# Image-text fusion block: patch embedding, selective scan, attention, MLP and experts

A Trainium2 kernel in raw Bass, and a series of changes to it. Each change is traced through the code, then its result is given.

The kernel handles 32 samples as eight groups of four, 564 tokens a group, cut into five token tiles. Each engine runs its own program in one block: `sp` moves data, the tensor engine does matmuls and transposes into the eight PSUM banks of `P`, the scalar engine evaluates the activations, the vector engine runs the scan and many evacuations, and Pool handles normalisation scales, row broadcasts and accumulation. Group 0 is peeled, and a `Fori` loop covers groups 1 to 7, in which the experts of the preceding group overlap the scan of the current one. All ordering between engines is by hand: a `Signal` counts a fixed number of increments per group, and `at(g, k)` gives the value to wait for. `Chain` does the same for dependent instructions on one engine.

## The inputs

The reference program's inputs, by name, type and shape:

~~~text
x: float32 [32, 3, 128, 128]
txt: float32 [32, 77, 192]
L0_tok_conv_w: float32 [192, 3, 16, 16]
L0_tok_conv_b: float32 [192]
L0_tok_pos_table: float32 [1024, 192]
L0_attn_w_norm1: float32 [192]
L0_attn_W_in: float32 [384, 192]
L0_attn_W_gate: float32 [384, 192]
L0_attn_W_xproj: float32 [128, 384]
L0_attn_W_dt: float32 [384, 96]
L0_attn_b_dt: float32 [384]
L0_attn_A_log: float32 [384, 16]
L0_attn_D_skip: float32 [384]
L0_attn_W_out: float32 [192, 384]
L0_attn_w_ffn_norm: float32 [192]
L0_attn_W_up: float32 [512, 192]
L0_attn_W_gate_ffn: float32 [512, 192]
L0_attn_W_down: float32 [192, 512]
L0_ffn_ln1_g: float32 [192]
L0_ffn_ln1_b: float32 [192]
L0_ffn_in_w: float32 [576, 192]
L0_ffn_in_b: float32 [576]
L0_ffn_out_w: float32 [192, 192]
L0_ffn_out_b: float32 [192]
L0_ffn_mlp_w1: float32 [192, 768]
L0_ffn_mlp_b1: float32 [768]
L0_ffn_mlp_w2: float32 [768, 192]
L0_ffn_mlp_b2: float32 [192]
L0_ffn_ln2_g: float32 [192]
L0_ffn_ln2_b: float32 [192]
L0_ffn_gate_w: float32 [4, 192]
L0_ffn_gate_b: float32 [4]
L0_ffn_exp_w1: float32 [4, 192, 768]
L0_ffn_exp_b1: float32 [4, 768]
L0_ffn_exp_w2: float32 [4, 768, 192]
L0_ffn_exp_b2: float32 [4, 192]
~~~

## The kernel

This version passes the check below. Parts that the changes do not touch are left out, as marked.

~~~python
import concourse.bass as bass
from concourse import mybir
from contextlib import ExitStack
ALU = mybir.AluOpType
ACT = mybir.ActivationFunctionType
AX = mybir.AxisListType
F32 = mybir.dt.float32
B, C_IN, IMG, PATCH = 32, 3, 128, 16
SIDE = IMG // PATCH
NP, NTXT = SIDE * SIDE, 77
L = NP + NTXT
E = 192
E1 = E - 128
KC = C_IN * PATCH * PATCH // 128
GB = 4
G = B // GB
N = GB * L
CH = N // 2
TILES = [(t, min(128, N - t)) for t in range(0, N, 128)]
NT = len(TILES)
DI, S, R = 384, 16, 96
MD = DI // 128
HF = 512
MF = HF // 128
H, HD = 12, E // 12
HP = 32
MH = H * HP // 128
HID, NEXP = 768, 4
MM = HID // 128
LH = [(0, 71), (71, 70)]
VW = HD + 1
LP = L + 1
NPAD = GB * LP
STEPS = S * MD
BURST = 6
NB = STEPS // BURST
NABAR, NRING, NBC, NROW = 7, 4, 2, 4
SPC = 30.0
VEC = {}
# ... lines 40 to 42 left out
VW_ALL = sum(w for _, w in VEC.values())
WEIGHTS = {"cw": (KC, E), "win": (2, DI), "wgate": (2, DI), "wxp": (MD, 128), "wdt": (1, DI), "wout": (MD, E),
           "wgf": (2, HF), "wup": (2, HF), "wdn": (MF, E), "wq": (2, MH * 128), "wk": (2, MH * 128),
           "wv": (2, E), "wo": (2, E), "mw1": (2, HID), "mw2": (MM, E), "gw": (2, NEXP),
           "ew1": (NEXP * 2, HID), "ew2": (NEXP * MM, E)}
ORDER = ["cw", "win", "wgate", "wxp", "wdt", "wout", "wgf", "wup", "wdn", "wq", "wk", "wv", "wo",
         "mw1", "mw2", "gw", "ew1", "ew2"]
class Signal:
    def __init__(self, sem, per):
        self.sem, self.per = sem, per
    def at(self, g, k=None):
        return g * self.per + (self.per if k is None else k)
class Chain:
    def __init__(self, signal, eng):
        self.signal, self.eng, self.k, self.g = signal, eng, 0, 0
    def begin(self, g):
        self.g, self.k = g, 0
    def link(self, ins):
        self.k += 1
        ins.then_inc(self.signal.sem, 1)
        self.eng.wait_ge(self.signal.sem, self.signal.at(self.g, self.k))
    def end(self):
        assert self.k == self.signal.per, self.k
def early_fusion_program(nc, dram, out):
    with ExitStack() as ctx:
        def sb(name, *shape):
            return ctx.enter_context(nc.sbuf_tensor(name, list(shape), F32))
        def signal(name, per):
            return Signal(ctx.enter_context(nc.semaphore(name)), per)
        W = {n: sb("w_" + n, 128, *WEIGHTS[n]) for n in ORDER}
        vec = sb("vec", 128, VW_ALL)
        ident = sb("ident", 128, 128)
        posb = sb("posb", 128, E)
        mb2 = sb("mb2", 128, E)
        eb2 = sb("eb2", NEXP, E)
# ... lines 78 to 101 left out
        def cut(n, width):
            nonlocal o
            v = region[:, o:o + n * width].rearrange("p (a b) -> p a b", a=n)
            o += n * width
            return v
# ... lines 107 to 124 left out
        def tanh_of(u):
            return th[:, u % 2, :]
        def ctxr(q):
            return cv[:, q, :]
        P = ctx.enter_context(nc.psum_tensor("P", [128, 8, 512], F32))
        def V(name, i=0, rows=128):
            return vec[0:rows, VEC[name][0] + i:VEC[name][0] + i + 1]
        s_w = signal("weights_in", 0)
        s_c = signal("constants_in", 0)
        s_setup = signal("setup_done", 0)
        s_past = {n: signal("past_wait_" + n, 0) for n in ("pe", "dve", "pool")}
        s_negA = signal("negA_ready", 0)
        s_xp = signal("patches_in", 16)
        s_txt = signal("text_in", 16)
        s_place = signal("patches_placed", 64)
        s_row = [signal(f"rows_in_{r}", 32 * S // NROW) for r in range(NROW)]
        s_out = signal("out_written", 16 * NT)
        s_conv, e_conv = signal("conv_done", 2), signal("conv_evac", 2)
        s_norm = signal("normalised", 4 * NT)
        s_tr, e_tr = signal("transposed", 10), signal("transposed_evac", 20)
        s_mv, s_sc = signal("moments", 4), signal("scales", 4)
        s_zg, s_tanh, e_z = signal("z_gate_done", 6), signal("z_tanh", 6), signal("z_evac", 6)
        s_xpj, e_xpj = signal("xproj_done", 2), signal("xproj_evac", 2)
        s_dtp, s_dtc, s_sp, e_dt = signal("dt_done", 6), signal("dt_clamped", 6), signal("softplus_log", 6), signal("dt_evac", 6)
        s_acc0 = signal("acc_init", MD)
        s_rst = signal("scan_reset", 1)
        s_bc = signal("bc_broadcast", S)
        s_ab = signal("abar_ready", STEPS)
        s_bx, s_h, s_hc = signal("bx", STEPS), signal("h", STEPS), signal("hc", STEPS)
        s_add = signal("y_added", STEPS)
        s_wo, e_wo = signal("wout_done", NT), signal("wout_evac", NT)
        s_gu, s_tg, e_gu = signal("gate_up_done", 8), signal("ffn_tanh", 8), signal("gate_up_evac", 8)
# ... lines 157 to 176 left out
        SETUP = 13
        def hold(eng, name):
            eng.sem_inc(s_past[name].sem, 1)
        def padded(view):
            return view.rearrange("p (b l) -> p b l", b=GB)[:, :, 1:LP]
        def tok(view):
            return view.rearrange("p (b l) -> p b l", b=GB)
        block = ctx.enter_context(nc.Block())
        @block.sync
        def _(sp):
            for n in ORDER:
                sp.dma_start(W[n][:], dram[n]).then_inc(s_w.sem, 16)
            for dst, n in ((vec, "vec"), (posb, "pos"), (cv[:, 0, :], "cb"), (mb2, "mb2"), (eb2, "eb2"),
                           (ident, "ident"), (earlier, "earlier")):
                sp.dma_start(dst[:] if dst is not None else dst, dram[n]).then_inc(s_c.sem, 16)
            def group(g, first):
                if not first:
                    sp.wait_ge(s_conv.sem, s_conv.at(g - 1))
                sp.dma_start(xp[:], dram["patches"][g, :, :, :]).then_inc(s_xp.sem, 16)
                if not first:
                    sp.wait_ge(s_h1x.sem, s_h1x.at(g - 1))
                sp.dma_start(h0[:], dram["txt"][g, :, :, :]).then_inc(s_txt.sem, 16)
                sp.wait_ge(s_txt.sem, s_txt.at(g))
                sp.wait_ge(e_conv.sem, e_conv.at(g))
                for b in range(GB):
                    t, r = divmod(b * L, 128)
                    sp.dma_start(h0[r:r + NP, t, :], cv[NP * (b % 2):NP * (b % 2) + NP, b // 2, :]
                                 ).then_inc(s_place.sem, 16)
                sp.wait_ge(e_xpj.sem, e_xpj.at(g))
                for s in range(S):
                    if s >= NROW:
                        sp.wait_ge(s_bc.sem, s_bc.at(g, s - NROW + 1))
                    elif not first:
                        sp.wait_ge(s_bc.sem, s_bc.at(g - 1))
                    row = brows[32 * (s % NROW):32 * (s % NROW) + 1, :]
                    sp.dma_start(row[:, 0:N], xd[R + s:R + s + 1, :]).then_inc(s_row[s % NROW].sem, 16)
                    sp.dma_start(row[:, N:2 * N], xd[R + S + s:R + S + s + 1, :]).then_inc(s_row[s % NROW].sem, 16)
                if not first:
                    store(g - 1)
            def store(g):
                for t, (t0, rows) in enumerate(TILES):
                    sp.wait_ge(e_e2.sem, e_e2.at(g, (NEXP - 1) * NT + t + 1))
                    sp.dma_start(out[g, t0:t0 + rows, :], acc2[0:rows, t, :]).then_inc(s_out.sem, 16)
            group(0, True)
            with sp.Fori(1, G) as g:
                group(g, False)
            store(G - 1)
            sp.wait_ge(s_out.sem, s_out.at(G - 1))
        @block.tensor
        def _(pe):
            def mm(*a, **k):
                return nc.tensor.matmul(*a, **k)
            def transposes(g, k):
                for t, (t0, rows) in enumerate(TILES):
                    if k != 3:
                        pe.wait_ge(s_norm.sem, s_norm.at(g, min(k, 3) * NT + t + 1))
                    src = xa if k == 3 else hn
                    hold(pe, "pe")
                    bank0 = P[:, 0, t0:t0 + rows] if t < 4 else P[:, 2, 0:rows]
                    bank1 = P[0:E1, 1, t0:t0 + rows] if t < 4 else P[0:E1, 2, 64:64 + rows]
                    nc.tensor.transpose(bank0, src[0:rows, t, 0:128], ident[0:rows, 0:rows])
                    last = nc.tensor.transpose(bank1, src[0:rows, t, 128:E], ident[0:rows, 0:rows])
                    if t in (3, 4):
                        last.then_inc(s_tr.sem, 1)
            def to_tokens(g, k, lhs, rhs, ready, done, freed, ks):
                for t, (t0, rows) in enumerate(TILES):
                    if t >= 4:
                        pe.wait_ge(freed.sem, freed.at(g, t - 3))
                    for j, (kt, kr) in enumerate(ks):
                        last = mm(P[0:rows, t % 4, 0:E], lhs[0:kr, kt, t0:t0 + rows], rhs[0:kr, kt, :],
                                  start=(j == 0), stop=(j == len(ks) - 1))
                    last.then_inc(done.sem, 1)
            def k2(bank, w, m, c, src=None, k1=E1):
                src = hT if src is None else src
                mm(bank, w[:, 0, 128 * m:128 * m + 128], src[:, 0, CH * c:CH * c + CH], start=True, stop=False)
                return mm(bank, w[0:k1, 1, 128 * m:128 * m + 128], src[0:k1, 1, CH * c:CH * c + CH],
                          start=False, stop=True)
            def front_a(g, first):
                pe.wait_ge(s_xp.sem, s_xp.at(g))
                if not first:
                    pe.wait_ge(e_b2.sem, e_b2.at(g - 1))
                for t in range(2):
                    for kt in range(KC):
                        last = mm(P[:, t, 0:E], xp[:, kt, 128 * t:128 * t + 128], W["cw"][:, kt, :],
                                  start=(kt == 0), stop=(kt == KC - 1))
                    last.then_inc(s_conv.sem, 1)
                pe.wait_ge(e_conv.sem, e_conv.at(g))
                transposes(g, 0)
                pe.wait_ge(e_tr.sem, e_tr.at(g, 4))
                for u in range(2 * MD):
                    m, c = divmod(u, 2)
# ... lines 268 to 272 left out
                for c in range(2):
                    for kt in range(MD):
                        last = mm(P[:, c, 0:CH], W["wxp"][:, kt, :], zu[:, kt, CH * c:CH * c + CH],
                                  start=(kt == 0), stop=(kt == MD - 1))
                    last.then_inc(s_xpj.sem, 1)
                pe.wait_ge(e_xpj.sem, e_xpj.at(g))
                for u in range(2 * MD):
# ... lines 280 to 282 left out
            def experts(g):
                for j in range(48):
                    e, r = divmod(j, 12)
                    m, c = divmod(r, 2)
                    if j >= BURST:
                        pe.wait_ge(e_e1.sem, e_e1.at(g, j - BURST + 1))
                    k2(P[:, j % BURST, 0:CH], W["ew1"][:, 2 * e:2 * e + 2, :], m, c, xmT).then_inc(s_e1.sem, 1)
                    if r == 5 and e >= 1:
                        expert_out(g, e - 1)
                expert_out(g, NEXP - 1)
            def expert_out(g, e):
                pe.wait_ge(e_e1.sem, e_e1.at(g, 12 * e + 12))
                for t, (t0, rows) in enumerate(TILES):
                    n = e * NT + t
                    if n >= 2:
                        pe.wait_ge(e_e2.sem, e_e2.at(g, n - 1))
                    for kt in range(MM):
                        last = mm(P[0:rows, 6 + n % 2, 0:E], ge[:, kt, t0:t0 + rows],
                                  W["ew2"][:, e * MM + kt, :], start=(kt == 0), stop=(kt == MM - 1))
                    last.then_inc(s_e2.sem, 1)
            def scores(g, b):
                for i in range(4):
                    q, hg = divmod(i, 2)
                    x = score_unit(b, 0, i)
                    free_unit(g, x)
                    q0, qr = LH[q]
                    for h in unit_heads(hg):
                        p0 = HP * (h % 4)
                        col = (h // 4) * L
                        last = mm(P[0:qr, 2 * (x % 3) + h % 2, col:col + L],
                                  qT[p0:p0 + HP, h // 4, b * L + q0:b * L + q0 + qr],
                                  kT[p0:p0 + HP, h // 4, b * L:b * L + L], start=True, stop=True)
                    last.then_inc(s_S.sem, 1)
            def unit_heads(hg):
                return [4 * c + 2 * hg + a for c in range(MH) for a in range(2)]
            def score_unit(b, kind, i):
                return 8 * b + 4 * kind + i
            def free_unit(g, x):
                if x >= 3:
                    b, r = divmod(x - 3, 8)
                    if r < 4:
                        pe.wait_ge(e_S.sem, e_S.at(g, 4 * b + r + 1))
                    else:
                        pe.wait_ge(e_S2.sem, e_S2.at(g, 4 * b + r - 4 + 1))
            def scores_t(g, b):
                for i in range(4):
                    kh, hg = divmod(i, 2)
                    x = score_unit(b, 1, i)
                    free_unit(g, x)
                    k0, kr = LH[kh]
                    for h in unit_heads(hg):
                        p0 = HP * (h % 4)
                        col = (h // 4) * L
                        last = mm(P[0:kr, 2 * (x % 3) + h % 2, col:col + L],
                                  kT[p0:p0 + HP, h // 4, b * L + k0:b * L + k0 + kr],
                                  qa[p0:p0 + HP, h // 4, b * L:b * L + L], start=True, stop=True)
                    last.then_inc(s_S2.sem, 1)
            def attention(g):
                pe.wait_ge(e_qk.sem, e_qk.at(g))
                pe.wait_ge(e_v.sem, e_v.at(g))
                scores(g, 0)
                for b in range(GB):
                    pe.wait_ge(e_S.sem, e_S.at(g, 4 * b + 4))
                    if b:
                        pe.wait_ge(e_cT.sem, e_cT.at(g, 2 * b))
                    for q, (q0, qr) in enumerate(LH):
                        for m in range(MH):
                            last = nc.tensor.transpose(P[:, 6, m * L + q0:m * L + q0 + qr],
                                                       negm[0:qr, q, 128 * m:128 * m + 128], ident[0:qr, 0:qr])
                    last.then_inc(s_nm.sem, 1)
                    pe.wait_ge(e_nm.sem, e_nm.at(g, b + 1))
                    scores_t(g, b)
                    if b + 1 < GB:
                        scores(g, b + 1)
                    if b:
                        pe.wait_ge(e_cx.sem, e_cx.at(g, 2 * b))
                    pe.wait_ge(e_S2.sem, e_S2.at(g, 4 * b + 4))
                    for q, (q0, qr) in enumerate(LH):
                        for h in range(H):
                            for kh, (k0, kr) in enumerate(LH):
                                col = 256 * q + VW * h
                                last = mm(P[0:qr, 7, col:col + VW], pT[0:kr, kh * H + (h % 4) * MH + h // 4, q0:q0 + qr],
                                          vaug[0:kr, 2 * b + kh, VW * h:VW * h + VW],
                                          start=(kh == 0), stop=(kh == 1))
                    last.then_inc(s_cx.sem, 1)
                    pe.wait_ge(e_cx.sem, e_cx.at(g, 2 * b + 2))
                    for q, (q0, qr) in enumerate(LH):
                        nc.tensor.transpose(P[:, 6, q0:q0 + qr], ctxr(q)[0:qr, 0:128], ident[0:qr, 0:qr])
                        last = nc.tensor.transpose(P[0:E1, 6, 256 + q0:256 + q0 + qr], ctxr(q)[0:qr, 128:E],
                                                   ident[0:qr, 0:qr])
                    last.then_inc(s_cT.sem, 1)
            def front_b(g, moe_before):
                if moe_before:
                    pe.wait_ge(e_e2.sem, e_e2.at(g - 1))
                pe.wait_ge(s_add.sem, s_add.at(g))
                to_tokens(g, 0, acc, W["wout"], None, s_wo, e_wo, [(k, 128) for k in range(MD)])
                pe.wait_ge(e_wo.sem, e_wo.at(g))
                transposes(g, 1)
                pe.wait_ge(e_tr.sem, e_tr.at(g, 8))
                for u in range(2 * MF):
                    m, c = divmod(u, 2)
# ... lines 384 to 390 left out
                transposes(g, 2)
                pe.wait_ge(e_tr.sem, e_tr.at(g, 12))
                for u in range(4 * MH):
                    m, c = divmod(u % (2 * MH), 2)
                    if u >= 4:
                        pe.wait_ge(e_qk.sem, e_qk.at(g, u - 3))
                    k2(P[:, 4 + u % 4, 0:CH], W["wq"] if u < 2 * MH else W["wk"], m, c).then_inc(s_qk.sem, 1)
                for u in range(2 * GB):
                    b, kh = divmod(u, 2)
# ... lines 400 to 408 left out
                to_tokens(g, 0, hT, W["wo"], None, s_ow, e_ow, [(0, 128), (1, E1 + 1)])
                pe.wait_ge(e_ow.sem, e_ow.at(g))
                transposes(g, 3)
                pe.wait_ge(e_tr.sem, e_tr.at(g, 16))
                for u in range(2 * MM):
                    m, c = divmod(u, 2)
# ... lines 415 to 420 left out
                transposes(g, 4)
                pe.wait_ge(e_tr.sem, e_tr.at(g, 20))
                for t, (t0, rows) in enumerate(TILES):
                    mm(P[0:rows, 4, NEXP * t:NEXP * t + NEXP], xmT[:, 0, t0:t0 + rows], W["gw"][:, 0, :],
                       start=True, stop=False)
                    last = mm(P[0:rows, 4, NEXP * t:NEXP * t + NEXP], xmT[0:E1 + 1, 1, t0:t0 + rows],
                              W["gw"][0:E1 + 1, 1, :], start=False, stop=True)
                last.then_inc(s_lg.sem, 1)
                pe.wait_ge(s_cmb.sem, s_cmb.at(g))
                for t, (t0, rows) in enumerate(TILES):
                    dst = P[0:NEXP, 5, t0:t0 + rows] if t < 4 else P[0:NEXP, 6, 0:rows]
                    last = nc.tensor.transpose(dst, comb[0:rows, t, :], ident[0:rows, 0:rows])
                    if t in (3, 4):
                        last.then_inc(s_cbT.sem, 1)
                pe.wait_ge(e_cbT.sem, e_cbT.at(g))
                for t, (t0, rows) in enumerate(TILES):
                    if t >= 4:
                        pe.wait_ge(e_b2.sem, e_b2.at(g, t - 3))
                    mm(P[0:rows, t % 4, 0:E], combT[:, t0:t0 + rows], eb2[:, :], start=True,
                       stop=True).then_inc(s_b2.sem, 1)
            pe.wait_ge(s_w.sem, 16 * len(ORDER))
            pe.wait_ge(s_c.sem, 16 * 7)
            pe.wait_ge(s_setup.sem, SETUP)
            front_a(0, True)
            front_b(0, False)
            with pe.Fori(1, G) as g:
                front_a(g, False)
                pe.wait_ge(e_dt.sem, e_dt.at(g))
                experts(g - 1)
                front_b(g, True)
            pe.wait_ge(e_b2.sem, e_b2.at(G - 1))
            experts(G - 1)
        @block.scalar
        def _(act):
            chain = Chain(c_act, act)
            def A(out_, in_, func, **k):
                return nc.scalar.activation(out_, in_, func, **k)
            def evac_transposed(g, k, dst, scale, bias):
                parts = [(0, P[:, 0, 0:512], dst[:, 0, 0:512], 0, 128), (0, P[0:E1, 1, 0:512], dst[0:E1, 1, 0:512], 1, E1),
                         (1, P[:, 2, 0:N - 512], dst[:, 0, 512:N], 0, 128),
                         (1, P[0:E1, 2, 64:64 + N - 512], dst[0:E1, 1, 512:N], 1, E1)]
                for late, src, d, slab, rows in parts:
                    act.wait_ge(s_tr.sem, s_tr.at(g, 2 * k + 1 + late))
                    kw = {}
                    if scale:
                        kw["scale"] = V(scale, slab, rows)
                    if bias:
                        kw["bias"] = V(bias, slab, rows)
                    A(d, src, ACT.Identity, **kw).then_inc(e_tr.sem, 1)
            def front_a(g, first):
                chain.begin(g)
                evac_transposed(g, 0, hT, "w1n", None)
                for u in range(2 * MD):
                    m, c = divmod(u, 2)
                    act.wait_ge(s_zg.sem, s_zg.at(g, u + 1))
                    if u >= 2:
                        act.wait_ge(e_z.sem, e_z.at(g, u - 1))
                    A(tanh_of(u), P[:, 5 + 2 * (u % 2), 0:CH], ACT.Tanh, scale=0.5).then_inc(s_tanh.sem, 1)
                for c in range(2):
                    act.wait_ge(s_xpj.sem, s_xpj.at(g, c + 1))
                    A(xd[:, CH * c:CH * c + CH], P[:, c, 0:CH], ACT.Copy).then_inc(e_xpj.sem, 1)
                for u in range(2 * MD):
                    m, c = divmod(u, 2)
                    act.wait_ge(s_dtc.sem, s_dtc.at(g, u + 1))
                    chain.link(A(dt[:, m, CH * c:CH * c + CH], dt[:, m, CH * c:CH * c + CH], ACT.Exp))
                for u in range(2 * MD):
# ... lines 487 to 490 left out
            def decay(g, j, first):
                s, m = divmod(j, MD)
                if j < MD:
                    act.wait_ge(e_dt.sem, e_dt.at(g, 2 * m + 2))
                if j == 0:
                    act.wait_ge(s_rst.sem, s_rst.at(g))
                if j >= NABAR:
                    act.wait_ge(s_h.sem, s_h.at(g, j - NABAR + 1))
                A(padded(abar[:, j % NABAR, :]), tok(dt[:, m, :]), ACT.Exp,
                  scale=negA[:, m * S + s:m * S + s + 1]).then_inc(s_ab.sem, 1)
            def hidden(g, j):
                e, r = divmod(j, 12)
                m, c = divmod(r, 2)
                act.wait_ge(s_e1.sem, s_e1.at(g, j + 1))
                if e and r == 0:
                    act.wait_ge(s_e2.sem, s_e2.at(g, e * NT))
                if e == 0 and r == 0:
                    pass
                A(ge[:, m, CH * c:CH * c + CH], P[:, j % BURST, 0:CH], ACT.Gelu,
                  bias=V("eb1", e * MM + m)).then_inc(e_e1.sem, 1)
            def scan_and_experts(g, scan, ge_group):
                for k in range(NB):
                    if scan:
                        for j in range(BURST * k, BURST * k + BURST):
                            decay(g, j, False)
                    if ge_group is not None:
                        for j in range(BURST * k, BURST * k + BURST):
                            hidden(ge_group, j)
            def front_b(g):
                evac_transposed(g, 1, hT, "wfn", None)
                for u in range(2 * MF):
                    act.wait_ge(s_gu.sem, s_gu.at(g, u + 1))
                    if u >= 2:
                        act.wait_ge(e_gu.sem, e_gu.at(g, u - 1))
                    A(tanh_of(u), P[:, 4 + 2 * (u % 2), 0:CH], ACT.Tanh, scale=0.5).then_inc(s_tg.sem, 1)
                evac_transposed(g, 2, hT, "g1", "b1")
                for b in range(GB):
                    for i in range(4):
                        kh, hg = divmod(i, 2)
                        x = 8 * b + 4 + i
                        k0, kr = LH[kh]
                        act.wait_ge(s_S2.sem, s_S2.at(g, 4 * b + i + 1))
                        if b and i == 0:
                            act.wait_ge(s_cx.sem, s_cx.at(g, b))
                        dst = pT[0:kr, kh * H + 6 * hg:kh * H + 6 * hg + 6, :].rearrange("p (a c) l -> p a (c l)", a=2)
                        A(dst, P[0:kr, 2 * (x % 3):2 * (x % 3) + 2, 0:3 * L], ACT.Exp).then_inc(e_S2.sem, 1)
                evac_transposed(g, 3, hT, None, None)
                for u in range(2 * MM):
                    m, c = divmod(u, 2)
                    act.wait_ge(s_m1.sem, s_m1.at(g, u + 1))
                    A(g1[:, m, CH * c:CH * c + CH], P[:, 4 + u % 4, 0:CH], ACT.Gelu, bias=V("mb1", m)
                      ).then_inc(e_m1.sem, 1)
                evac_transposed(g, 4, xmT, "g2", "b2")
                act.wait_ge(s_mx.sem, s_mx.at(g))
                A(gs[:, 2, :], gs[:, 1, :], ACT.Exp).then_inc(s_ex.sem, 1)
# ... lines 546 to 558 left out
        def _(dve):
            chain = Chain(c_dve, dve)
            link = chain.link
            T = nc.vector
            def moments(src, g, k):
                for t, (t0, rows) in enumerate(TILES):
                    ins = T.bn_stats(stats[0:rows, t, :], src[0:rows, t, :])
                link(ins)
                hold(dve, "dve")
                for t, (t0, rows) in enumerate(TILES):
                    ins = T.bn_aggr(mv[0:rows, t, :], stats[0:rows, t, :])
                ins.then_inc(s_mv.sem, 1)
                dve.wait_ge(s_sc.sem, s_sc.at(g, k + 1))
            def scaled(dst, src, col, rows, t, centre=True):
                s = sm[0:rows, col, t:t + 1]
                if centre:
                    return T.tensor_scalar(dst[0:rows, t, :], src[0:rows, t, :], mv[0:rows, t, 0:1], s,
                                           ALU.subtract, ALU.mult)
                return T.tensor_scalar(dst[0:rows, t, :], src[0:rows, t, :], s, None, ALU.mult)
            def plus_psum(g, dst, src, done, evac):
                for t, (t0, rows) in enumerate(TILES):
                    dve.wait_ge(done.sem, done.at(g, t + 1))
                    T.tensor_tensor(dst[0:rows, t, :], src[0:rows, t, :], P[0:rows, t % 4, 0:E], ALU.add
                                    ).then_inc(evac.sem, 1)
                dve.wait_ge(evac.sem, evac.at(g))
            def front_a(g, first):
# ... lines 585 to 614 left out
                for m in range(MD):
                    T.tensor_scalar(acc[:, m, :], zu[:, m, :], V("dsk", m), None, ALU.mult).then_inc(s_acc0.sem, 1)
                link(T.memset(abar[:, :, :].rearrange("p a (b l) -> p a b l", l=LP)[:, :, :, 0:1], 0.0))
                T.memset(ring[:, :, :].rearrange("p a (b l) -> p a b l", l=LP)[:, :, :, 0:1], 0.0).then_inc(s_rst.sem, 1)
# ... lines 619 to 622 left out
            def bx(g, j, first):
                s, m = divmod(j, MD)
                if j == 0:
                    dve.wait_ge(s_rst.sem, s_rst.at(g))
                if m == 0:
                    dve.wait_ge(s_bc.sem, s_bc.at(g, s + 1))
                if j >= NRING:
                    dve.wait_ge(s_add.sem, s_add.at(g, j - NRING + 1))
                T.tensor_tensor(padded(ring[:, j % NRING, :]), tok(zu[:, m, :]), tok(bc[:, s % NBC, 0:N]),
                                ALU.mult).then_inc(s_bx.sem, 1)
            def scan(g, j):
                dve.wait_ge(s_bx.sem, s_bx.at(g, j + 1))
                dve.wait_ge(s_ab.sem, s_ab.at(g, j + 1))
                v = ring[:, j % NRING, :]
                T.tensor_tensor_scan(v, abar[:, j % NABAR, :], v, 0.0, ALU.mult, ALU.add).then_inc(s_h.sem, 1)
            def hc(g, j):
                s, m = divmod(j, MD)
                dve.wait_ge(s_h.sem, s_h.at(g, j + 1))
                v = padded(ring[:, j % NRING, :])
                T.tensor_tensor(v, v, tok(bc[:, s % NBC, N:2 * N]), ALU.mult).then_inc(s_hc.sem, 1)
            def expert_add(g, n):
                e, t = divmod(n, NT)
                rows = TILES[t][1]
                dve.wait_ge(s_e2.sem, s_e2.at(g, n + 1))
                if e:
                    dve.wait_ge(e_e2.sem, e_e2.at(g, n - NT + 1))
                else:
                    dve.wait_ge(e_b2.sem, e_b2.at(g))
                T.scalar_tensor_tensor(out=acc2[0:rows, t, :], in0=P[0:rows, 6 + n % 2, 0:E],
                                       scalar=comb[0:rows, t, e:e + 1], in1=acc2[0:rows, t, :],
                                       op0=ALU.mult, op1=ALU.add).then_inc(e_e2.sem, 1)
            def scan_and_experts(g, ge_group):
                for j in range(STEPS + 2):
                    if j < STEPS:
                        bx(g, j, False)
                    if 1 <= j <= STEPS:
                        scan(g, j - 1)
                    if j >= 2:
                        hc(g, j - 2)
                    if ge_group is not None and j >= 14 and (j - 14) % 12 < NT and j < STEPS:
                        expert_add(ge_group, (j - 14) // 12 * NT + (j - 14) % 12)
                if ge_group is not None:
                    for t in range(NT):
                        expert_add(ge_group, (NEXP - 1) * NT + t)
            def front_b(g):
                plus_psum(g, xa, xa, s_wo, e_wo)
                moments(xa, g, 1)
                for t, (t0, rows) in enumerate(TILES):
                    scaled(hn, xa, 2, rows, t, centre=False).then_inc(s_norm.sem, 1)
                for t, (t0, rows) in enumerate(TILES):
                    ins = T.tensor_tensor(h0[0:rows, t, :], h0[0:rows, t, :], xa[0:rows, t, :], ALU.add)
                link(ins)
                for u in range(2 * MF):
                    m, c = divmod(u, 2)
                    dve.wait_ge(s_tg.sem, s_tg.at(g, u + 1))
                    v = gf[:, m, CH * c:CH * c + CH]
# ... lines 679 to 686 left out
                for u in range(4 * MH):
# ... lines 688 to 693 left out
                    else:
                        ins = T.tensor_scalar(kT[:, m, CH * c:CH * c + CH], src, V("kb", m), None, ALU.add)
                    ins.then_inc(e_qk.sem, 1)
                link(T.memset(vaug[:, :, :].rearrange("p a (h w) -> p a h w", w=VW)[:, :, :, HD:VW], 1.0))
                for u in range(2 * GB):
                    b, kh = divmod(u, 2)
                    kr = LH[kh][1]
                    dve.wait_ge(s_v.sem, s_v.at(g, u + 1))
                    T.tensor_copy(vaug[0:kr, u, :].rearrange("p (h w) -> p h w", w=VW)[:, :, 0:HD],
                                  P[0:kr, u % 4, 0:E].rearrange("p (h w) -> p h w", w=HD)).then_inc(e_v.sem, 1)
                def maxima(b):
                    for i in range(4):
                        q, hg = divmod(i, 2)
                        qr = LH[q][1]
                        x = 8 * b + i
                        dve.wait_ge(s_S.sem, s_S.at(g, 4 * b + i + 1))
                        if b and i == 0:
                            dve.wait_ge(s_nm.sem, s_nm.at(g, b))
                        dst = negm[0:qr, q, :].rearrange("p (c r w) -> p r c w", r=4, w=HP)[:, 2 * hg:2 * hg + 2, :, HD]
                        src = P[0:qr, 2 * (x % 3):2 * (x % 3) + 2, 0:3 * L].rearrange("p a (c l) -> p a c l", l=L)
                        T.tensor_reduce(dst, src, AX.X, ALU.max,
                                        negate=True).then_inc(e_S.sem, 1)
                maxima(0)
                for b in range(GB):
                    dve.wait_ge(s_nm.sem, s_nm.at(g, b + 1))
                    T.tensor_tensor(qa[:, :, b * L:b * L + L], qT[:, :, b * L:b * L + L],
                                    P[:, 6, 0:MH * L].rearrange("p (m l) -> p m l", m=MH), ALU.add
                                    ).then_inc(e_nm.sem, 1)
                    if b + 1 < GB:
                        maxima(b + 1)
                    dve.wait_ge(s_cx.sem, s_cx.at(g, b + 1))
                    for q, (q0, qr) in enumerate(LH):
                        src = P[0:qr, 7, 256 * q:256 * q + H * VW].rearrange("p (h w) -> p h w", w=VW)
# ... lines 727 to 734 left out
                for t, (t0, rows) in enumerate(TILES):
                    dve.wait_ge(s_ow.sem, s_ow.at(g, t + 1))
                    T.tensor_tensor(xa[0:rows, t, :], xa[0:rows, t, :], P[0:rows, t % 4, 0:E], ALU.add
                                    ).then_inc(e_ow.sem, 1)
                dve.wait_ge(e_ow.sem, e_ow.at(g))
                for t, (t0, rows) in enumerate(TILES):
                    dve.wait_ge(s_m2.sem, s_m2.at(g, t + 1))
# ... lines 742 to 797 left out
            dve.wait_ge(s_negA.sem, 1)
            T.tensor_scalar(negA[:], negA[:], -1.0, None, ALU.mult).then_inc(s_negA.sem, 1)
            front_a(0, True)
            scan_and_experts(0, None)
# ... lines 802 to 809 left out
        def _(pool):
            chain = Chain(c_pool, pool)
            link = chain.link
            Q = nc.gpsimd
            def power(dst, src):
                return Q.tensor_tensor(sm[:, dst, :], sm[:, src, :], half[:], ALU.pow)
            def scales(g, k):
                pool.wait_ge(s_mv.sem, s_mv.at(g, k + 1))
                mean, var = mv[:, :, 0], mv[:, :, 1]
                if k == 1:
                    link(Q.tensor_tensor(sm[:, 0, :], mean, mean, ALU.mult))
                    link(Q.tensor_tensor(sm[:, 0, :], sm[:, 0, :], var, ALU.add))
                    hold(pool, "pool")
                    link(Q.tensor_scalar(sm[:, 1, :], sm[:, 0, :], 1e-6, None, ALU.add))
                    power(2, 1).then_inc(s_sc.sem, 1)
                    return
                hold(pool, "pool")
                link(Q.tensor_scalar(sm[:, 1, :], var, 1e-5, None, ALU.add))
                if k == 3:
                    power(2, 1).then_inc(s_sc.sem, 1)
                    return
                link(power(2, 1))
                link(Q.tensor_tensor(sm[:, 3, :], var, sm[:, 2, :], ALU.mult))
                link(Q.tensor_tensor(sm[:, 4, :], sm[:, 3, :], sm[:, 2, :], ALU.mult))
                hold(pool, "pool")
                link(Q.tensor_scalar(sm[:, 3, :], sm[:, 4, :], 1e-6 if k == 0 else 1e-5, None, ALU.add))
                link(power(5, 3))
                Q.tensor_tensor(sm[:, 6, :], sm[:, 2, :], sm[:, 5, :], ALU.mult).then_inc(s_sc.sem, 1)
            def broadcast(g, s):
                pool.wait_ge(s_row[s % NROW].sem, s_row[s % NROW].at(g, 32 * (s // NROW + 1)))
                if s >= NBC:
                    pool.wait_ge(s_hc.sem, s_hc.at(g, MD * (s - NBC + 1)))
                elif s == 0:
                    pool.wait_ge(s_rst.sem, s_rst.at(g))
                r = 32 * (s % NROW)
                if s >= NBC:
                    pool.wait_ge(s_add.sem, s_add.at(g, MD * (s - NBC + 1)))
                hold(pool, "pool")
                Q.partition_broadcast(bc[:, s % NBC, :], brows[r:r + 1, :]).then_inc(s_bc.sem, 1)
                pool.wait_ge(s_bc.sem, s_bc.at(g, s + 1))
            def group(g, first):
                chain.begin(g)
                scales(g, 0)
                pool.wait_ge(s_acc0.sem, s_acc0.at(g))
                broadcast(g, 0)
                broadcast(g, 1)
                for j in range(STEPS):
                    s, m = divmod(j, MD)
                    pool.wait_ge(s_hc.sem, s_hc.at(g, j + 1))
                    if s:
                        pool.wait_ge(s_add.sem, s_add.at(g, j - MD + 1))
                    y = tok(acc[:, m, :])
                    Q.tensor_tensor(y, y, padded(ring[:, j % NRING, :]), ALU.add).then_inc(s_add.sem, 1)
                    if m == MD - 1 and s + NBC < S:
                        broadcast(g, s + NBC)
                for k in (1, 2):
                    scales(g, k)
                for t, (t0, rows) in enumerate(TILES):
                    pool.wait_ge(e_ow.sem, e_ow.at(g, t + 1))
                    Q.tensor_tensor(hn[0:rows, t, :], xa[0:rows, t, :], mb2[0:rows, :], ALU.add
                                    ).then_inc(s_x5b.sem, 1)
                if not first:
                    pool.wait_ge(s_out.sem, s_out.at(g - 1))
                pool.wait_ge(e_m2.sem, e_m2.at(g))
                for t, (t0, rows) in enumerate(TILES):
                    Q.tensor_tensor(acc2[0:rows, t, :], h0[0:rows, t, :], hn[0:rows, t, :], ALU.add
                                    ).then_inc(s_h1x.sem, 1)
                scales(g, 3)
                chain.end()
            pool.wait_ge(s_setup.sem, SETUP)
            pool.wait_ge(s_c.sem, 16 * 7)
            group(0, True)
            with pool.Fori(1, G) as g:
                group(g, False)
def layouts(np, i):
    f = lambda a: np.ascontiguousarray(np.asarray(a, np.float32))
    def tiles(a, m=None):
        k = -(-a.shape[0] // 128)
        out = np.zeros((k * 128, a.shape[1]), np.float32)
        out[:a.shape[0]] = a
        return out.reshape(k, 128, -1).transpose(1, 0, 2)
    def cols(v, k):
        out = np.zeros(k * 128, np.float32)
        out[:v.size] = v.reshape(-1)
        return out.reshape(k, 128).T
    def heads(a):
        out = np.zeros((H, HP) + a.shape[1:], np.float32)
        out[:, :HD] = a.reshape((H, HD) + a.shape[1:])
        return out.reshape((H * HP,) + a.shape[1:])
    w = {n: np.asarray(v) for n, v in i.items()}
    A, F = "L0_attn_", "L0_ffn_"
# ... lines 901 to 918 left out
    a = {"patches": x, "txt": t.reshape(G, NT, 128, E).transpose(0, 2, 1, 3),
# ... lines 920 to 931 left out
         "pos": np.concatenate([pos, pos]), "cb": np.tile(w["L0_tok_conv_b"], (128, 1)),
         "mb2": np.tile(w[F + "mlp_b2"], (128, 1)), "eb2": w[F + "exp_b2"],
         "ident": np.eye(128), "earlier": np.tile(np.tril(np.ones((NEXP, NEXP)), -1), (128, 1, 1))}
    return {n: f(v) for n, v in a.items()}
def kernel(**inputs):
# ... lines 937 to 941 left out
    for name, a in layouts(np, inputs).items():
        arrays["in_" + name] = a
        dram[name] = nc.dram_tensor("in_" + name, a.shape, F32, kind="ExternalInput").ap()
    out = nc.dram_tensor("out", (B, L, E), F32, kind="ExternalOutput").ap()
# ... lines 946 to 949 left out
~~~

## The check

Each version is built for the chip and then run in the instruction-level simulator with its race detector on. The run must end, and the outputs must be finite and agree with the reference within bounds. A version can fail by a data race (a PSUM bank conflict among them), a semaphore race, a deadlock, NaN or inf, wrong values, a read of memory that it has not written, or a refusal by the build. The simulator fills memory that was never written with NaN and refuses most reads of bytes that still belong to an earlier tile.

## Change 1, to the kernel above

~~~diff
--- before.py
+++ after.py
@@ -306,15 +306,13 @@
                     x = score_unit(b, 0, i)
                     free_unit(g, x)
                     q0, qr = LH[q]
-                    for h in unit_heads(hg):
+                    for h in range(6 * hg, 6 * hg + 6):
                         p0 = HP * (h % 4)
-                        col = (h // 4) * L
-                        last = mm(P[0:qr, 2 * (x % 3) + h % 2, col:col + L],
+                        col = (h % 3) * L
+                        last = mm(P[0:qr, 2 * (x % 3) + (h % 6) // 3, col:col + L],
                                   qT[p0:p0 + HP, h // 4, b * L + q0:b * L + q0 + qr],
                                   kT[p0:p0 + HP, h // 4, b * L:b * L + L], start=True, stop=True)
                     last.then_inc(s_S.sem, 1)
-            def unit_heads(hg):
-                return [4 * c + 2 * hg + a for c in range(MH) for a in range(2)]
             def score_unit(b, kind, i):
                 return 8 * b + 4 * kind + i
             def free_unit(g, x):
@@ -330,10 +328,10 @@
                     x = score_unit(b, 1, i)
                     free_unit(g, x)
                     k0, kr = LH[kh]
-                    for h in unit_heads(hg):
+                    for h in range(6 * hg, 6 * hg + 6):
                         p0 = HP * (h % 4)
-                        col = (h // 4) * L
-                        last = mm(P[0:kr, 2 * (x % 3) + h % 2, col:col + L],
+                        col = (h % 3) * L
+                        last = mm(P[0:kr, 2 * (x % 3) + (h % 6) // 3, col:col + L],
                                   kT[p0:p0 + HP, h // 4, b * L + k0:b * L + k0 + kr],
                                   qa[p0:p0 + HP, h // 4, b * L:b * L + L], start=True, stop=True)
                     last.then_inc(s_S2.sem, 1)
~~~

The change makes `scores` and `scores_t` place heads `6 * hg` to `6 * hg + 5` in order in a unit's two banks, three columns each, and drops `unit_heads`. Two things are to be checked: whether `maxima` and the `pT` reads in `attention` attribute each bank and column to the head now stored there, and whether matmuls from different row groups `p0` never write one bank of `P` together.

`maxima` files bank `a`, column `c` of a unit under head `4 * c + 2 * hg + a`, while `scores` now puts head `6 * hg + 3 * a + c` there. In the first unit, bank 0, column 1 holds head 1, and its maximum goes to head 4. The Exp evacuation fills slot `6 * hg + 3 * a + c` of `pT`, so slot 3 receives head 3, yet `attention` reads `(h % 4) * MH + h // 4`, slot 3, for head 1. Neither reader follows the new placement.

In unit x = 0, head 0 has `p0` 0 and head 1 has `p0` 32. For both `(h % 6) // 3` is 0, so both write bank 0, rows 0 to 70, at columns 0 and 141. No wait stands between the two matmuls. The Trainium skill's PSUM page says that different row tiles may not access one bank at the same time, and that software must order them. This pair opens `scores(g, 0)`, before any maximum is filed, so the unordered bank writes are met before the misplaced heads.

Verdict: it fails with a data race.

Result: the version failed with a data race.

~~~text
PsumBankConflict: PSUM bank conflict (core 0): PE WRITE(P) and the earlier PE WRITE(P) both use PSUM bank 0, partitions 0-31, and nothing orders them: the earlier instruction is PE instruction #186 and engine PE is only synchronized with PE instructions through #185. PSUM collision: two Tensor Engine matmuls from different row tiles (stationary operands at SBUF partitions 0 and 32, tiling mode 32x128) write the same PSUM bank quadrant (partitions 0-70 and 0-70) without ordering. The PE array runs different row tiles of one tiling mode concurrently; on trn2 this is NRT error 1004 (PSUM_COLLISION) at 4 or more fp32 columns per matmul and silently wrong sums at 1-2 columns. Order the two with a semaphore wait, or put them on different banks. (neuron-cc's scheduler fences such pairs, in a pass concourse does not run; Tile serializes the accesses to each PSUM bank.)
[cut]
~~~

## Change 2, to the kernel above

~~~diff
--- before.py
+++ after.py
@@ -361,7 +361,7 @@
                         for h in range(H):
                             for kh, (k0, kr) in enumerate(LH):
                                 col = 256 * q + VW * h
-                                last = mm(P[0:qr, 7, col:col + VW], pT[0:kr, kh * H + (h % 4) * MH + h // 4, q0:q0 + qr],
+                                last = mm(P[0:qr, 7, col:col + VW], pT[0:kr, kh * H + h, q0:q0 + qr],
                                           vaug[0:kr, 2 * b + kh, VW * h:VW * h + VW],
                                           start=(kh == 0), stop=(kh == 1))
                     last.then_inc(s_cx.sem, 1)
~~~

The change makes the context matmuls in `attention` read head `h` from slot `kh * H + h` of `pT`. Two things are to be checked: whether that slot holds the exponentials of head `h`, given where `scores_t` puts each head in `P`, and whether the wait on `e_S2` covers every `pT` slot that the matmuls read for the current `b`.

`unit_heads(hg)` yields `4 * c + 2 * hg + a`, and `scores_t` stores that head in bank `a` (`h % 2`) at column `c` (`h // 4`). The scalar engine's Exp copies bank `a`, column `c` into slot `kh * H + 6 * hg + 3 * a + c` of `pT`. Head `h` therefore lies at `3 * (h % 4) + h // 4`, which equals `h` only for heads 0 and 11. Head 1 lies in slot 3, and slot 1 holds head 4. Ten of twelve heads now multiply another head's exponentials by their own columns of `vaug`, and the column of ones in `vaug` sums that other head's exponentials too.

For each `b` the scalar engine issues four Exps, filling slots 0 to 5, 6 to 11, 12 to 17 and 18 to 23, each incrementing `e_S2`. The tensor engine waits for `e_S2.at(g, 4 * b + 4)`, all four, and reads slots 0 to 23. Every slot is written and ordered, so the values are finite, but the attention weights belong to the wrong heads.

Verdict: it gives wrong values.

Result: the version gave wrong values.

~~~text
output 0 (32, 141, 192): relative error 6.339e-01 (under 2e-2 is asked for); farthest at (29, 109, 187): -8.212002754211426 for 16.998149871826172
~~~

## Change 3, to the kernel above

~~~diff
--- before.py
+++ after.py
@@ -448,7 +448,6 @@
                 pe.wait_ge(e_dt.sem, e_dt.at(g))
                 experts(g - 1)
                 front_b(g, True)
-            pe.wait_ge(e_b2.sem, e_b2.at(G - 1))
             experts(G - 1)
         @block.scalar
         def _(act):
~~~

The change removes the tensor engine's wait on `e_b2` before the final `experts(G - 1)`. Two things are to be checked: whether the vector engine's reads of the `s_b2` results in banks 0 to 3 of `P` are ordered before `experts` writes those banks, and whether banks 6 and 7 are free of earlier readers when `expert_out` first writes them.

`front_b` ends with five `s_b2` matmuls into banks `t % 4`: 0, 1, 2, 3, 0. Only t = 4 waits, on `e_b2.at(g, t - 3)`, a single evacuation, so the tensor engine leaves with the reads for t = 1 to 4 unordered. Inside the loop `front_a` waits for `e_b2.at(g - 1)` ahead of `experts(g - 1)`, but no `front_a` follows the last group. `experts` waits on `e_e1` only from j = 6, so j = 0 to 5 write banks 0 to 5 at once. At j = 1 the matmul writes bank 1 while the vector engine may still be reading, or not yet have read, the t = 1 result there. The Trainium skill's PSUM page names such a pair a bank collision. At j = 0 the t = 4 result in bank 0 may be overwritten unread too.

`expert_out` first runs at j = 17, behind `e_e1.at(g, 12)`. Bank 6 was released by `e_cbT.at(g)`, and the `g1` Gelus that read bank 7 precede the hidden Gelus in the scalar engine's FIFO. The unordered access is in banks 0 to 3.

Verdict: it fails with a data race.

Result: the version failed with a data race.

~~~text
PsumBankConflict: PSUM bank conflict (core 0): DVE READ(P) and the earlier PE WRITE(P) both use PSUM bank 1, partitions 0-31, and nothing orders them: the earlier instruction is PE instruction #7219 and engine DVE is only synchronized with PE instructions through #7213. Two engines may not access one 2048-byte PSUM bank within the same 32-partition quadrant at the same time, reads included and whether or not their bytes overlap (here partitions 0-127 on PE and 0-127 on DVE): the bank is one single-ported RAM per partition and the hardware does not arbitrate. On trn2 the NEFF runs to completion and NRT reports TRAINIUM_NC_ERROR_TYPE_PSUM_COLLISION (NRT_EXEC_COMPLETED_WITH_ERR, code 1004), a colliding read can return corrupted data and a colliding Activation or DVE write is mostly dropped; measured for every pairing of a PE write, an Activation read or write and a DVE read or write in one block, clean across quadrants and across banks. Order the two with a semaphore wait, or put them on different banks. (neuron-cc's scheduler fences such pairs, in a pass concourse does not run; Tile serializes the accesses to each PSUM bank.)
[cut]
~~~

## Change 4, to the kernel above

~~~diff
--- before.py
+++ after.py
@@ -54,15 +54,15 @@
         return g * self.per + (self.per if k is None else k)
 class Chain:
     def __init__(self, signal, eng):
-        self.signal, self.eng, self.k, self.g = signal, eng, 0, 0
+        self.rises, self.eng, self.k, self.g = signal, eng, 0, 0
     def begin(self, g):
         self.g, self.k = g, 0
     def link(self, ins):
         self.k += 1
-        ins.then_inc(self.signal.sem, 1)
-        self.eng.wait_ge(self.signal.sem, self.signal.at(self.g, self.k))
+        ins.then_inc(self.rises.sem, 1)
+        self.eng.wait_ge(self.rises.sem, self.rises.at(self.g, self.k))
     def end(self):
-        assert self.k == self.signal.per, self.k
+        assert self.k == self.rises.per, self.k
 def early_fusion_program(nc, dram, out):
     with ExitStack() as ctx:
         def sb(name, *shape):
@@ -330,10 +330,10 @@
                     x = score_unit(b, 1, i)
                     free_unit(g, x)
                     k0, kr = LH[kh]
-                    for h in unit_heads(hg):
+                    for h in range(6 * hg, 6 * hg + 6):
                         p0 = HP * (h % 4)
-                        col = (h // 4) * L
-                        last = mm(P[0:kr, 2 * (x % 3) + h % 2, col:col + L],
+                        col = (h % 3) * L
+                        last = mm(P[0:kr, 2 * (x % 3) + (h % 6) // 3, col:col + L],
                                   kT[p0:p0 + HP, h // 4, b * L + k0:b * L + k0 + kr],
                                   qa[p0:p0 + HP, h // 4, b * L:b * L + L], start=True, stop=True)
                     last.then_inc(s_S2.sem, 1)
@@ -361,7 +361,7 @@
                         for h in range(H):
                             for kh, (k0, kr) in enumerate(LH):
                                 col = 256 * q + VW * h
-                                last = mm(P[0:qr, 7, col:col + VW], pT[0:kr, kh * H + (h % 4) * MH + h // 4, q0:q0 + qr],
+                                last = mm(P[0:qr, 7, col:col + VW], pT[0:kr, kh * H + h, q0:q0 + qr],
                                           vaug[0:kr, 2 * b + kh, VW * h:VW * h + VW],
                                           start=(kh == 0), stop=(kh == 1))
                     last.then_inc(s_cx.sem, 1)
~~~

The change renames a `Chain` attribute, stores heads in natural order in `scores_t`, and reads `pT` at `kh * H + h` in `attention`. Two things are to be checked: whether the `pT` slot read for head `h` is the one filled from that head's bank and column, and whether `scores_t` matmuls from different row groups `p0` never write one bank of `P` together.

`scores_t` now stores head `6 * hg + 3 * a + c` in bank `a`, column `c`. The Exp evacuation copies that place to slot `kh * H + 6 * hg + 3 * a + c`, which is `kh * H + h`, the slot that `attention` now reads. `scores` keeps `unit_heads`, so `maxima` still files each maximum under its own head. The rename is consistent too: `__init__` sets `self.rises`, and `link` and `end` read it. The first place holds.

For b = 0 and i = 0, `score_unit(b, 1, i)` is 4, so the unit takes banks 2 and 3, and `free_unit` waits once, for `e_S.at(g, 2)`. Heads 0, 1 and 2 have `(h % 6) // 3` equal to 0 and share bank 2, while their `p0` values are 0, 32 and 64. Heads 0 and 1 write rows 0 to 70 of that bank, at columns 0 and 141, with no wait between them. The array runs different row tiles of one tiling mode concurrently, and nothing here keeps these two off one bank quadrant. The two writes are unordered and collide in bank 2.

Verdict: it fails with a data race.

Result: the version failed with a data race.

~~~text
PsumBankConflict: PSUM bank conflict (core 0): PE WRITE(P) and the earlier PE WRITE(P) both use PSUM bank 2, partitions 0-31, and nothing orders them: the earlier instruction is PE instruction #216 and engine PE is only synchronized with PE instructions through #215. PSUM collision: two Tensor Engine matmuls from different row tiles (stationary operands at SBUF partitions 0 and 32, tiling mode 32x128) write the same PSUM bank quadrant (partitions 0-70 and 0-70) without ordering. The PE array runs different row tiles of one tiling mode concurrently; on trn2 this is NRT error 1004 (PSUM_COLLISION) at 4 or more fp32 columns per matmul and silently wrong sums at 1-2 columns. Order the two with a semaphore wait, or put them on different banks. (neuron-cc's scheduler fences such pairs, in a pass concourse does not run; Tile serializes the accesses to each PSUM bank.)
[cut]
~~~

## Change 5, to the kernel above

This one passes the check and is taken as given; later changes start from it.

~~~diff
--- before.py
+++ after.py
@@ -54,15 +54,15 @@
         return g * self.per + (self.per if k is None else k)
 class Chain:
     def __init__(self, signal, eng):
-        self.signal, self.eng, self.k, self.g = signal, eng, 0, 0
+        self.rises, self.eng, self.k, self.g = signal, eng, 0, 0
     def begin(self, g):
         self.g, self.k = g, 0
     def link(self, ins):
         self.k += 1
-        ins.then_inc(self.signal.sem, 1)
-        self.eng.wait_ge(self.signal.sem, self.signal.at(self.g, self.k))
+        ins.then_inc(self.rises.sem, 1)
+        self.eng.wait_ge(self.rises.sem, self.rises.at(self.g, self.k))
     def end(self):
-        assert self.k == self.signal.per, self.k
+        assert self.k == self.rises.per, self.k
 def early_fusion_program(nc, dram, out):
     with ExitStack() as ctx:
         def sb(name, *shape):
@@ -228,7 +228,9 @@
                 return nc.tensor.matmul(*a, **k)
             def transposes(g, k):
                 for t, (t0, rows) in enumerate(TILES):
-                    if k != 3:
+                    if k == 3:
+                        pe.wait_ge(e_ow.sem, e_ow.at(g, t + 1))
+                    else:
                         pe.wait_ge(s_norm.sem, s_norm.at(g, min(k, 3) * NT + t + 1))
                     src = xa if k == 3 else hn
                     hold(pe, "pe")
~~~

## Change 6, on top of change 5

~~~diff
--- before.py
+++ after.py
@@ -228,9 +228,7 @@
                 return nc.tensor.matmul(*a, **k)
             def transposes(g, k):
                 for t, (t0, rows) in enumerate(TILES):
-                    if k == 3:
-                        pe.wait_ge(e_ow.sem, e_ow.at(g, t + 1))
-                    else:
+                    if k != 3:
                         pe.wait_ge(s_norm.sem, s_norm.at(g, min(k, 3) * NT + t + 1))
                     src = xa if k == 3 else hn
                     hold(pe, "pe")
~~~

The change removes the per-tile wait on `e_ow` from `transposes` when `k == 3`, leaving the other values of `k` waiting on `s_norm`. Two things are to be checked: whether the wait on `e_ow` in `front_b` orders every update of `xa` before the transposes read it, and whether it also orders the vector engine's reads of banks 0 to 2 of `P` before they are overwritten.

`front_b` holds `pe.wait_ge(e_ow.sem, e_ow.at(g))` between the `W["wo"]` matmuls and `transposes(g, 3)`, and that line stays. The vector engine adds bank `t % 4` into `xa` tile by tile, and each of the five adds carries `.then_inc(e_ow.sem, 1)`. `e_ow.at(g)` is the whole group's count, so the tensor engine passes only after all five, which includes each count of 1 to 5 that the version it starts from asked for per tile. Pool's loop over `e_ow` reads `xa` and writes `hn`, which is not the source when k is 3. Every one of these updates of `xa` precedes the transposes.

The same adds read banks 0, 1, 2, 3 and 0 again. The transposes write banks 0 and 1 for t below 4 and bank 2 for t = 4. An increment attached to an engine instruction fires when that instruction completes, so the full count means that all these reads are over, the second read of bank 0 included. For the other values of k the wait on `s_norm` is unchanged.

Verdict: it passes the check.

Result: the version passed the check.
